# A change to a kernel

A Trainium2 kernel in raw Bass. Each change is traced through the code before it is run; then its result is given, and at the end why.

## The kernel

This version passes the check below. Parts that the changes do not touch are left out, as marked.

~~~python
from contextlib import ExitStack
import concourse.bass as bass
from concourse import mybir
P = 128
TILES = 8
SLOTS = 4
GROUP = P * TILES
WIN = 2 * P
F32 = mybir.dt.float32
BF16 = mybir.dt.bfloat16
FP8 = mybir.dt.float8e4
I32 = mybir.dt.int32
# ... lines 13 to 20 left out
CAP = 32
QB4 = P // CAP
NSRC = (18, 16, 16, 16, 16, 16)
NTILE = (18, 16, 16, 16, 16, 17)
OVR = 1
def build(nc, x, src, dst, edge_attr, edge_weight, W1, b1, W2, b2, W3, b3, L2_W, L2_b,
          L3_W, L3_b, gamma, beta, out):
    N, D = x.shape
# ... lines 29 to 32 left out
    NB = -(-N // P)
    NFULL = N // P
    NREST = N - NFULL * P
    GFULL = E // GROUP
    EREST = E - GFULL * GROUP
    TP = EREST // TILES
    NG = -(-E // GROUP)
# ... lines 40 to 44 left out
    NGRP = -(-NB // QB4)
    NSB = NB + 1
    SLOTW = NGRP * NSB
    NBATCH = len(NSRC)
    FIRST_TILE = [sum(NTILE[:b]) for b in range(NBATCH)]
    G_COLS = [n * P // 4 for n in NSRC]
    BATCH_COLS = [g + n * P // 2 for g, n in zip(G_COLS, NTILE)]
    BATCH_AT = [sum(BATCH_COLS[:b]) for b in range(NBATCH)]
    ROW_COLS = sum(BATCH_COLS)
    KEYS = 2 * NB
    ctx = ExitStack()
    with ctx:
# ... lines 57 to 67 left out
            def local(name):
                if name not in names:
                    names[name] = held.enter_context(nc.semaphore(name))
                return names[name]
# ... lines 72 to 74 left out
        wslot = sb("wslot", [P, SLOTW])
# ... lines 76 to 87 left out
        ov_rows = sb("ov_rows", [P, OVR, D])
# ... lines 89 to 99 left out
        A_END = 30144
        assert A_MSG + SLOTS * TILES * D <= A_END
        arena = sb("arena", [P, A_END])
        def part(at, n, dt=F32):
            return arena[:, at:at + n] if dt == F32 else arena[:, at:at + n].bitcast(dt)
# ... lines 105 to 116 left out
        src_lo = sb("src_lo", [P, NG + 1, TILES])
        src_hi = sb("src_hi", [P, NG + 1, TILES])
# ... lines 119 to 126 left out
        banks = pb("banks", [P, 8, 512])
# ... lines 128 to 130 left out
        table = nc.dram_tensor("node_table", (NB * P, D), F32).ap()
        table_v = table.rearrange("(p b) f -> p b f", p=P)
        in_order = nc.dram_tensor("node_rows", ((NB + 1) * P, D), F32).ap()
        gs = nc.dram_tensor("onehots", (NGRP * P, ROW_COLS), F32).ap()
# ... lines 135 to 325 left out
        CHUNKS = -(-NG * TILES // P)
# ... lines 327 to 345 left out
        held, local = stage()
# ... lines 347 to 352 left out
        with nc.Block() as block:
# ... lines 354 to 402 left out
            def _(act):
                act.wait_ge(hi_turned, 1)
                for c in range(0, CHUNKS, 4):
                    n, rows = min(4, CHUNKS - c), min(P, NG * TILES - c * P)
# ... lines 407 to 418 left out
        with nc.Block() as block:
# ... lines 420 to 432 left out
            def _(dve):
# ... lines 434 to 447 left out
                def turn(t, last):
                    for j in range(4):
                        g = t * 4 + j
                        if j < 3:
                            make(g + 1, t, j + 1)
                        elif not last:
                            make(g + 1, t + 1, 0)
                        weight(g, j)
# ... lines 456 to 522 left out
            def _(pool):
                pool.sem_inc(cell_kept, 2)
                with pool.Fori(0, NT4) as t:
                    for j in range(4):
# ... lines 527 to 529 left out
                        here = in_cell[:, bass.ds(blk, 2)]
# ... lines 531 to 624 left out
        def aggregate_block(weighted):
            TG = SLOTS
            turns = NG // TG
            idx_ready, hot_ready, gathered, summed = (slot_sems(f"agg_{n}") for n in ("idx", "onehot", "gathered", "summed"))
            step, window, taken, added, scaled, high, rest, middle, parts_ready = (
                sem(f"agg_{n}") for n in ("step", "window", "slot_taken", "added", "scaled", "high", "rest", "middle", "parts"))
            nstep = 2 if weighted else 1
            with nc.Block() as block:
                def at(t, j):
# ... lines 634 to 654 left out
                def _(pool):
# ... lines 656 to 660 left out
                    def gather(u, k):
                        pool.indirect_dma_start(
                            out=msg[:, u, k, :], out_offset=None, in_=table,
                            in_offset=bass.IndirectOffsetOnAxis(ap=idx[:, u, k:k + 1], axis=0),
                        ).then_inc(gathered[u], 16)
# ... lines 666 to 671 left out
                def _(dve):
# ... lines 673 to 688 left out
                    def add_sums(t, j):
                        l, u, n = at(t, j)
                        blk = dve.value_load(base_blk[0:1, bass.ds(l, 1)], min_val=0, max_val=NB - 1)
                        here = acc[:, bass.ds(blk * D, 2 * D)].rearrange("p (a f) -> p a f", a=2)
# ... lines 693 to 734 left out
        def count_sources():
            keys = onehot_b[:, 0, :, 0:2 * P].rearrange("p k (a e) -> p k a e", a=2)
            held, local = stage()
# ... lines 738 to 760 left out
        accD_raw = arena[:, 0:NGRP * QB4 * D]
        accD = accD_raw[:, 0:NB * D].rearrange("p (b f) -> p b f", f=D)
# ... lines 763 to 790 left out
        def place_slots():
            held, local = stage()
# ... lines 793 to 801 left out
            with nc.Block() as block:
# ... lines 803 to 819 left out
                def _(dve):
# ... lines 821 to 837 left out
                    def add_slots(g, u):
                        blk = dve.value_load(base_blk[0:1, bass.ds(g, 1)], min_val=0, max_val=NB - 1)
                        here = slots[:, bass.ds(blk * NSB, NSB)]
                        dve.wait_ge(summed, g + 3)
                        dve.wait_ge(placed, g + 3)
                        nc.vector.tensor_tensor(here, here, banks[:, u, 0:NSB], ALU.add).then_inc(placed, 1)
# ... lines 844 to 851 left out
                    def turn(g, u, more):
                        if more:
                            make_rows(g + 2, u)
                        add_slots(g, u)
                        if more:
                            make_values(g + 2, u)
                            make_tiles(g + 2, u)
# ... lines 859 to 888 left out
            with nc.Block() as block:
                def move(eng, v):
                    n = 0
                    for q in range(QB4):
                        rows = slice(q * CAP, (q + 1) * CAP)
                        for h in range(2):
                            frm = slots_v[(v * 2 + h) * CAP:(v * 2 + h + 1) * CAP, :, :, :]
                            to = plane[v * 2 + h].rearrange("p (d s) -> p d s", s=NSB)[rows, :, :]
                            if h == 0:
                                eng.dma_start(to, frm[:, :, q, :]).then_inc(moved, 16)
                            elif q:
                                eng.dma_start(to, frm[:, :, q - 1, :]).then_inc(moved, 16)
                            else:
                                eng.dma_start(to[:, 1:NGRP, :], frm[:, 0:NGRP - 1, QB4 - 1, :]).then_inc(moved, 16)
# ... lines 903 to 911 left out
                def _(dve):
                    nc.vector.memset(plane[1][0:CAP, 0:NSB], 0.0).then_inc(m_zero, 1)
                    nc.vector.memset(plane[3][0:CAP, 0:NSB], 0.0).then_inc(m_zero, 1)
# ... lines 915 to 919 left out
                    dve.wait_ge(moved, 16 * 4 * QB4)
# ... lines 921 to 967 left out
            with nc.Block() as block:
                @block.vector
                def _(dve):
                    nc.vector.memset(degrees, 0.0).then_inc(deg_zero, 1)
                    with dve.Fori(0, NGRP) as d:
                        for b in range(NBATCH):
                            at = bass.ds(d * NSB + FIRST_TILE[b], NTILE[b])
# ... lines 975 to 977 left out
                            by_tile_inner(src_tiles(b), lo_b[:, at]).then_inc(src_hot, 1)
                            if b != ACT_B:
                                dve.wait_ge(sent[b], d * 16 + 16)
                                by_tile_outer(s_part(b), dst_b[:, at]).then_inc(s_hot, 1)
# ... lines 982 to 984 left out
                def _(pe):
# ... lines 986 to 988 left out
                    with pe.Fori(0, NGRP) as d:
                        for b in range(NBATCH):
                            pe.wait_ge(src_hot, d * NBATCH + (b + 1))
                            pe.wait_ge(g_kept, d * NBATCH + (b + 1))
                            for i in range(NSRC[b]):
                                s = FIRST_TILE[b] + i
                                nc.tensor.matmul(degrees[:, s:s + 1], src_tiles(b)[:, :, i], ones_b[:, 0:1], start=False, stop=True,
                                                 skip_group_check=True)
                            if NTILE[b] > NSRC[b]:
                                nc.tensor.matmul(degrees, src_tiles(b)[:, :, NSRC[b]], hi_hot, start=False, stop=True, skip_group_check=True)
                            for i in range(NSRC[b]):
# ... lines 1000 to 1002 left out
                def _(act):
                    act.sem_inc(s_hot_a, 1)
                    with act.Fori(0, NGRP) as d:
                        act.wait_ge(s_hot_a, d + 1)
                        act.sem_inc(sent_seen, 1)
                        nc.scalar.activation(neg_key, dst_key[:, bass.ds(d * NSB + FIRST_TILE[ACT_B], NTILE[ACT_B])], ACT.Copy, scale=-1.0).then_inc(negated, 1)
                        act.wait_ge(negated, d + 1)
                        act.sem_inc(sent_seen, 1)
                        for b in range(NBATCH):
                            for i in range(b * 3, min(b * 3 + 3, NTILE[ACT_B])):
# ... lines 1013 to 1017 left out
                            g_part = packed[:, BATCH_AT[b]:BATCH_AT[b] + G_COLS[b]].bitcast(FP8)
                            for i in range(0, NSRC[b], 8):
                                n = min(8, NSRC[b] - i)
                                m = nc.scalar.copy(g_part[:, i * P:(i + n) * P], turned[b % 2][:, i * P:(i + n) * P], saturate=True)
                            m.then_inc(g_kept, 1)
                        act.wait_ge(s_far, d * NBATCH + NBATCH)
                        act.sem_inc(sent_seen, 1)
                        nc.scalar.activation(s_part(ACT_B), far, ACT.Relu, bias=1.0, scale=-1.0).then_inc(s_hot_a, 1)
                @block.sync
                def _(sp):
                    for b in range(NBATCH):
                        sp.sem_inc(sent[b], 16)
                    with sp.Fori(0, NGRP) as d:
                        for b in range(NBATCH):
                            sp.wait_ge(g_kept, d * NBATCH + (b + 3))
                            sp.sem_inc(both_seen, 1)
                            if b == ACT_B:
                                sp.wait_ge(s_hot_a, d + 2)
                            else:
                                sp.wait_ge(s_hot, d * (NBATCH - 1) + (b + 1))
                            sp.sem_inc(both_seen, 1)
                            sp.dma_start(gs[bass.ds(d * P, P), BATCH_AT[b]:BATCH_AT[b] + BATCH_COLS[b]],
                                         packed[:, BATCH_AT[b]:BATCH_AT[b] + BATCH_COLS[b]]).then_inc(sent[b], 16)
                    for b in range(NBATCH):
                        sp.wait_ge(sent[b], 16 * NGRP + 16)
# ... lines 1043 to 1065 stand in the diff
            rest_low, rest_top = (x_rest.bitcast(BF16).rearrange("p (n two) -> p n two", two=2)[:, :, i] for i in range(2))
            acc_top = accD_raw.bitcast(BF16).rearrange("p (n two) -> p n two", two=2)[:, :, 1]
# ... lines 1068 to 1139 stand in the diff
                        with act.Fori(1, NGRP - 1) as d:
                            turn(d + h * NGRP, h, False, False)
                        turn(h * NGRP + NGRP - 1, h, h + 1 < hops, False)
                @block.gpsimd
                def _(pool):
                    def add_up(g, d, c):
                        here = accD_raw[:, bass.ds(d * (QB4 * D), QB4 * D)].rearrange("p (q f) -> p q f", q=QB4)
                        start = frm[:, bass.ds(d * (QB4 * D), QB4 * D)].rearrange("p (q f) -> p q f", q=QB4)
                        sums = group_sums[:, :].rearrange("p (q f) -> p q f", q=QB4)[:, :, SUM_PARTS[c]]
                        if c == 0:
                            pool.wait_ge(evac, g + 2)
# ... lines 1151 to 1166 stand in the diff
                        nc.gpsimd.tensor_copy(idx_now[:, 0:1], idx_ov[:, bass.ds(d, 1)]).then_inc(ov_picked, 1)
                    def gather_overflow(g, h):
                        if h:
                            pool.wait_ge(x_stored, 32 * h)
                            pool.sem_inc(ov_seen, 1)
                        pool.wait_ge(ov_done, g + OVR)
                        pool.sem_inc(ov_seen, 1)
                        pool.wait_ge(ov_picked, g + 1)
                        pool.sem_inc(ov_seen, 1)
                        pool.indirect_dma_start(
                            out=ov_rows[:, 0, :], out_offset=None, in_=table,
                            in_offset=bass.IndirectOffsetOnAxis(ap=idx_now[:, 0:1], axis=0),
                        ).then_inc(ov_in, 16)
# ... lines 1180 to 1205 stand in the diff
                    nc.gpsimd.tensor_copy(idx_now[:, 0:1], idx_ov[:, 0:1]).then_inc(ov_picked, 1)
                    for h in range(hops):
                        turn(h * NGRP, 0, h)
                        with pool.Fori(1, NGRP) as d:
                            turn(d + h * NGRP, d, h)
                @block.vector
                def _(dve):
                    def split_x(b):
# ... lines 1214 to 1309 stand in the diff
                spmm(x_raw, accD_raw, 1)
            with nc.Else():
                aggregate_all(False)
        start_hop()
        with nc.If(fast_ok == 1):
            place_slots()
            with nc.Block() as block:
                @block.vector
                def _(dve):
                    nc.vector.memset(accD_raw[:, NB * D:NGRP * QB4 * D], 0.0)
            spmm(xc_raw, f01_raw, HOPS)
            with nc.Block() as block:
                @block.vector
                def _(dve):
                    nc.vector.tensor_copy(fcur, accD)
        with nc.Else():
            with nc.Fori(0, HOPS):
                aggregate_all(True)
                end_hop()
            count_sources()
        x_again, x_in_again = sem("x_again"), sem("x_in_again")
        with nc.Block() as block:
            @block.vector
            def _(dve):
# ... lines 1334 to 1336 left out
                nc.vector.memset(wslot[:, :], 1.0)
# ... lines 1338 to 1344 left out
        def layernorm(x, y, to):
            step, sq, rt = sem("ln_step"), sem("ln_squared"), sem("ln_root")
            with nc.Block() as block:
                @block.vector
                def _(dve):
# ... lines 1350 to 1355 left out
                    link(nc.vector.tensor_tensor(to, x, y, ALU.add))
                    link(nc.vector.tensor_reduce(s1[:, :], to, AX, ALU.add))
# ... lines 1358 to 1366 left out
                def _(act):
                    act.wait_ge(step, 4)
                    nc.scalar.activation(tmp[:, :, :], to, ACT.Square).then_inc(sq, 1)
# ... lines 1370 to 1373 left out
        def store_both(frm):
            s, r = sem("table_stored_again"), sem("rows_stored")
            with nc.Block() as block:
                @block.sync
                def _(sp):
                    sp.dma_start(table_v, frm).then_inc(s, 16)
# ... lines 1380 to 1385 left out
        def store_table(frm):
            s = sem("table_stored_again")
            with nc.Block() as block:
                @block.sync
                def _(sp):
                    sp.dma_start(table_v, frm).then_inc(s, 16)
# ... lines 1392 to 1395 left out
        HD = D + 1
# ... lines 1397 to 1399 left out
        AT = SLOTS * TILES * KS
        HT = AT + SLOTS * TILES * DE
        rows = f01_raw[:, 0:AT].rearrange("p (u k f) -> p u k f", u=SLOTS, k=TILES)
# ... lines 1403 to 1409 left out
        hot = l1_part(SLOTS * TILES * P // 2, BF16).rearrange("p (u k n) -> p u k n", u=SLOTS, k=TILES)
# ... lines 1411 to 1415 left out
        rest = l1_part(2 * TILES * D).rearrange("p (q k f) -> p q k f", q=2, k=TILES)
# ... lines 1417 to 1434 left out
        gathered, attr_in, dst_in, xwin_in, idx_ready = (slot_sems(f"l1_{n}") for n in ("gathered", "attr", "dst", "xwin", "idx"))
# ... lines 1436 to 1449 left out
        def half_steps(eng, step, looped, last):
            def turn(q0, g0, t0):
                for i in range(QT):
                    step(i, lambda lag: (q0(i - lag), g0((i - lag) // 2), t0((i - lag) // QT)))
# ... lines 1454 to 1466 left out
        with nc.Fori(0, sweeps1):
            with nc.Block() as block:
                @block.sync
                def _(sp):
# ... lines 1471 to 1474 left out
                    def load_xwin(g, u, free):
                        at = sp.value_load(first_at[0:1, bass.ds(g, 1)], min_val=0, max_val=NB * P - 1)
                        when(sp, transposed, free)
                        sp.dma_start(xwin[:, u, :], in_order[bass.ds(at, P), :]).then_inc(xwin_in[u], 16)
# ... lines 1479 to 1493 left out
                    for u in range(SLOTS):
                        g = (NT - 1) * SLOTS + u
                        at, p = (g, P) if g < GFULL else (g, TP) if g == GFULL and TP else (0, P if GFULL else TP)
# ... lines 1497 to 1500 left out
                def _(pool):
                    with pool.Fori(0, NT) as t:
                        for u in range(SLOTS):
# ... lines 1504 to 1506 left out
                            for k in range(TILES):
# ... lines 1508 to 1510 left out
                                ).then_inc(gathered[u], 16)
                @block.scalar
                def _(act):
                    def set_indices(g, u):
                        nc.scalar.copy(idx[:, u, :], src_i[:, bass.ds(g, 1), :].rearrange("p a k -> p (a k)")).then_inc(idx_ready[u], 1)
                    for u in range(SLOTS):
                        set_indices(u, u)
                    def step(i, at):
                        q3, g3, q2, g2, q1, (q, g, t) = at(L_MAP)[0], at(L_MAP)[1], at(L_LIN2)[0], at(L_LIN2)[1], at(L_LIN1)[0], at(0)
                        now, w, r = i % 2, (i - L_MAP) // 2 % NPARTS, (i - L_MAP) // 2 % 2
                        if live(q3) and now:
                            when(act, mapped, g3 + 1)
                            when(act, summed, g3 - (NPARTS - 1))
                            nc.scalar.copy(parts[:, w, :, 0:D], psM).then_inc(hi_ready, 1)
# ... lines 1525 to 1528 left out
                        if live(q3) and now:
                            when(act, rest_ready, g3 + 1)
                            nc.scalar.copy(parts[:, w, :, HD:HD + D], rest[:, r, :, :]).then_inc(mid_ready, 1)
# ... lines 1532 to 1543 left out
                def _(dve):
# ... lines 1545 to 1588 left out
                    def step(i, at):
# ... lines 1590 to 1605 left out
                        if live(done[0]) and now:
# ... lines 1607 to 1611 left out
                            here = acc[:, bass.ds(blk * HD, 2 * HD)].rearrange("p (a f) -> p a f", a=2)
# ... lines 1613 to 1726 left out
        def between_sums():
            held, local = stage()
# ... lines 1729 to 1744 left out
            with nc.Block() as block:
                @block.vector
                def _(dve):
                    n = [0]
                    def done(ins):
# ... lines 1750 to 1836 left out
                def _(pe):
                    def turn(i):
                        which, c = JOBS[i]
                        at = (tmp, xc)[which]
                        pe.wait_ge(given, i + 1)
                        if i >= 2:
                            pe.wait_ge(kept, i - 1)
                        for k in range(PAIRS):
                            b = c * CB + 2 * k
                            m = nc.tensor.transpose(banks[0:2 * D, 2 * (i % 2) + k // 4, k % 4 * P:(k % 4 + 1) * P],
                                                    at[:, b:b + 2, :].rearrange("p b f -> p (b f)"), ident[:, :])
                        m.then_inc(turned, 1)
# ... lines 1849 to 1907 left out
        store = sem("out_stored")
# ... lines 1909 to 1917 left out
def kernel(**inputs):
# ... lines 1919 to 1924 left out
    for name in _INS:
        a = np.ascontiguousarray(inputs[name])
        arrays[f"in_{name}"] = a
        args.append(nc.dram_tensor(f"in_{name}", a.shape, mb.dt.from_np(a.dtype), kind="ExternalInput").ap())
# ... lines 1929 to 1931 left out
~~~

## The check

Each version is built for the chip and then run in the instruction-level simulator with its race detector on. The run must end, and the outputs must be finite and agree with the reference within bounds. A version can fail by a data race, a semaphore race, a deadlock, NaN or inf, wrong values, a read of memory that it has not written, or a refusal by the build. The simulator fills memory that was never written with NaN and refuses most reads of bytes that still belong to an earlier tile.

## Change 1, to the kernel above

~~~diff
--- before.py
+++ after.py
@@ -1043,23 +1043,38 @@
             clear([negated, s_far, s_hot_a, deg_zero, sent_seen, both_seen, src_hot, turned_done, g_kept, s_hot, *sent])
             held.close()
         group_sums = sb("group_sums", [P, QB4 * 3 * D])
-        MT = max(NTILE)
         PW = 3 * D // 2
         x_rest = part(4800, 4800)
         next_rest = part(9600, 4800)
         MP_AT, RING_AT = 14400, 19776
-        mp = part(MP_AT, 3 * MT * PW).rearrange("p (r t w) -> p r t w", r=3, t=MT)
-        mp_b = part(MP_AT, 3 * MT * PW, BF16).rearrange("p (r t w) -> p r t w", r=3, t=MT)
-        mp_rest = mp[:, :, :, D // 2:PW]
-        mp_high = mp_b[:, :, :, 0:D]
-        mp_low, mp_mid = (mp_b[:, :, :, D + i:3 * D:2] for i in range(2))
-        ring = [part(RING_AT + b * max(BATCH_COLS), BATCH_COLS[b]) for b in range(NBATCH)]
-        assert MP_AT + 3 * MT * PW <= RING_AT and RING_AT + NBATCH * max(BATCH_COLS) <= A_END
+        FIRST, SECOND = range(NBATCH // 2), range(NBATCH // 2, NBATCH)
+        assert NBATCH % 2 == 0 and NTILE[2] * PW <= (NG + 1) * TILES and NTILE[3] * PW <= (NG + 1) * TILES
+        mp_words, mp_at = [], MP_AT
+        for b in range(NBATCH):
+            words = NTILE[b] * PW
+            if b in (2, 3):
+                mp_words.append((src_lo, src_hi)[b - 2].rearrange("p g k -> p (g k)")[:, 0:words])
+            else:
+                mp_words.append(part(mp_at, words))
+                mp_at += words
+        assert mp_at <= RING_AT
+        mp = [w.rearrange("p (t w) -> p t w", w=PW) for w in mp_words]
+        mp_b = [w.bitcast(BF16).rearrange("p (t w) -> p t w", w=2 * PW) for w in mp_words]
+        mp_rest = [m[:, :, D // 2:PW] for m in mp]
+        mp_high = [m[:, :, 0:D] for m in mp_b]
+        mp_low, mp_mid = ([m[:, :, D + i:3 * D:2] for m in mp_b] for i in range(2))
+        S_COLS = [n * P // 2 for n in NTILE]
+        G_AT = [RING_AT + sum(G_COLS[:b]) for b in range(NBATCH)]
+        S_AT = [RING_AT + sum(G_COLS) + sum(S_COLS[:b]) for b in range(NBATCH)]
+        g_ring = [part(G_AT[b], G_COLS[b], FP8) for b in range(NBATCH)]
+        s_ring = [part(S_AT[b], S_COLS[b], BF16) for b in range(NBATCH)]
+        assert RING_AT + ROW_COLS <= A_END
         SUM_PARTS = (slice(0, D), slice(D, 3 * D, 2), slice(D + 1, 3 * D, 2))
-        X_AHEAD = 2
+        X_AHEAD = NBATCH // 2
         LATE = NBATCH - 1
         EARLY_GROUPS = -(-FIRST_TILE[LATE] // QB4)
-        assert EARLY_GROUPS < NGRP - 3
+        LAST_TILE = (NGRP - 1) * QB4
+        assert EARLY_GROUPS < NGRP - 3 and LAST_TILE > FIRST_TILE[LATE]
         def spmm(x_raw, frm, hops):
             held, local = stage()
             x_top = x_raw.bitcast(BF16).rearrange("p (n two) -> p n two", two=2)[:, :, 1]
@@ -1068,72 +1083,94 @@
             next_low, next_top = (next_rest.bitcast(BF16).rearrange("p (n two) -> p n two", two=2)[:, :, i] for i in range(2))
             x_resting, x_ready, x_stored, x_moved, rest_moved, next_resting, next_split = (
                 local(f"mul_{n}") for n in ("x_rest", "x_ready", "x_stored", "x_moved", "rest_moved", "next_rest", "next_split"))
-            last_added, added_up, add_seen, top_seen, top_done, slot_seen, ov_seen, g_seen, ov_picked, g_done, s_done, m_done, r_done, lo_done, evac, ov_done, move_seen, split_seen = (
-                local(f"mul_{n}") for n in ("last_added", "added_up", "add_seen", "top_seen", "top_done", "slot_seen", "overflow_seen", "gather_seen", "overflow_picked", "gathered", "scattered", "weighted", "rest", "low", "evacuated", "overflow", "move_seen", "split_seen"))
-            ring_in = [local(f"mul_ring_in{b}") for b in range(NBATCH)]
+            last_added, added_up, add_seen, top_seen, top_done, slot_seen, ov_seen, g_seen, ov_picked, g_done, s_done, m_done, evac, ov_done, move_seen = (
+                local(f"mul_{n}") for n in ("last_added", "added_up", "add_seen", "top_seen", "top_done", "slot_seen", "overflow_seen", "gather_seen", "overflow_picked", "gathered", "scattered", "weighted", "evacuated", "overflow", "move_seen"))
+            g_in, s_in, r_done, lo_done = ([local(f"mul_{n}{b}") for b in range(NBATCH)] for n in ("gather_in", "scatter_in", "rest", "low"))
             ov_in = local("mul_ov_in")
             def batch(b):
                 return slice(FIRST_TILE[b] * D, (FIRST_TILE[b] + NSRC[b]) * D)
-            def bank_tiles(b, h):
-                n = NTILE[b] - NSRC[b] if h == 1 else 0
+            before_last = slice(FIRST_TILE[LATE] * D, LAST_TILE * D)
+            last_rows = slice(LAST_TILE * D, NB * D)
+            MOVES = NBATCH + 1
+            def half_tiles(b, i):
+                n = NTILE[b] - NSRC[b] if i == 1 else 0
                 per = NSRC[b] // 2
-                return slice(h * per, h * per + per + n), banks[:, 2 * (b % 2) + h, 0:(per + n) * D].rearrange("p (t f) -> p t f", f=D)
+                return slice(i * per, i * per + per + n), banks[:, 2 * (b % 2) + i, 0:(per + n) * D].rearrange("p (t f) -> p t f", f=D)
             with nc.Block() as block:
                 @block.sync
                 def _(sp):
-                    def fetch(g, d, b):
+                    def fetch_gather(g, d, b):
                         if not isinstance(g, int) or g > 0:
-                            sp.wait_ge(s_done, g * NBATCH + (b - NBATCH + 1 + 3))
+                            sp.wait_ge(g_done, g * (2 * NBATCH) + (2 * b + 2 - 2 * NBATCH))
                             sp.sem_inc(slot_seen, 1)
-                        sp.dma_start(ring[b], gs[bass.ds(d * P, P), BATCH_AT[b]:BATCH_AT[b] + BATCH_COLS[b]]).then_inc(ring_in[b], 16)
-                    def store(h, first, last, groups):
+                        sp.dma_start(g_ring[b].bitcast(F32), gs[bass.ds(d * P, P), BATCH_AT[b]:BATCH_AT[b] + G_COLS[b]]).then_inc(g_in[b], 16)
+                    def fetch_scatter(g, d, b):
+                        if not isinstance(g, int) or g > 0:
+                            sp.wait_ge(s_done, g * NBATCH + (b + 1 - NBATCH))
+                            sp.sem_inc(slot_seen, 1)
+                        sp.dma_start(s_ring[b].bitcast(F32), gs[bass.ds(d * P, P), BATCH_AT[b] + G_COLS[b]:BATCH_AT[b] + BATCH_COLS[b]]).then_inc(s_in[b], 16)
+                    def turn(g, d, before):
+                        for b in FIRST:
+                            fetch_gather(g, d, b)
+                        if before is not None:
+                            for b in SECOND:
+                                fetch_scatter(g - 1, before, b)
+                        for b in SECOND:
+                            fetch_gather(g, d, b)
+                        for b in FIRST:
+                            fetch_scatter(g, d, b)
+                    def store_early(h):
                         sp.wait_ge(ov_in, 16 * h * NGRP)
                         sp.sem_inc(slot_seen, 1)
-                        sp.wait_ge(added_up, 3 * ((h - 1) * NGRP + groups + 1))
+                        sp.wait_ge(added_up, 3 * h * NGRP)
                         sp.sem_inc(slot_seen, 1)
-                        sp.dma_start(table_v[:, first:last, :], accD[:, first:last, :]).then_inc(x_stored, 16)
+                        sp.dma_start(table_v[:, 0:LAST_TILE, :], accD[:, 0:LAST_TILE, :]).then_inc(x_stored, 16)
                     for h in range(hops):
-                        for b in range(NBATCH):
-                            fetch(h * NGRP, 0, b)
-                            if h and b == 1:
-                                store(h, 0, FIRST_TILE[LATE], EARLY_GROUPS)
-                        for b in range(NBATCH):
-                            fetch(h * NGRP + 1, 1, b)
+                        turn(h * NGRP, 0, NGRP - 1 if h else None)
+                        if h:
+                            store_early(h)
+                        turn(h * NGRP + 1, 1, 0)
                         with sp.Fori(2, NGRP) as d:
-                            for b in range(NBATCH):
-                                fetch(d + h * NGRP, d, b)
+                            turn(d + h * NGRP, d, d - 1)
+                    for b in SECOND:
+                        fetch_scatter(hops * NGRP - 1, NGRP - 1, b)
                 @block.scalar
                 def _(act):
                     def copy_sums(g):
-                        act.wait_ge(s_done, g * NBATCH + 3)
-                        act.wait_ge(added_up, g * 3)
+                        act.wait_ge(s_done, g * NBATCH + NBATCH)
+                        act.sem_inc(top_seen, 1)
+                        act.wait_ge(added_up, g * 3 + 3)
                         act.sem_inc(top_seen, 1)
                         nc.scalar.copy(group_sums[:, :].rearrange("p (q f) -> p q f", q=QB4), banks[:, 4:8, 0:3 * D]).then_inc(evac, 1)
-                    def move(h, b, groups):
-                        act.wait_ge(added_up, 3 * (h * NGRP + groups + 1))
+                    def move(cols, groups):
+                        act.wait_ge(added_up, 3 * (groups + 1))
                         act.sem_inc(move_seen, 1)
-                        nc.scalar.copy(x_raw[:, batch(b)], accD_raw[:, batch(b)]).then_inc(x_moved, 1)
+                        nc.scalar.copy(x_raw[:, cols], accD_raw[:, cols]).then_inc(x_moved, 1)
                     def turn(g, h, leaves, enters):
                         for b in range(NBATCH):
-                            n = g * NBATCH + b
-                            if enters and b == 3:
-                                move(h - 1, LATE, NGRP)
-                                act.wait_ge(ov_in, 16 * h * NGRP)
-                                act.sem_inc(move_seen, 1)
-                                act.dma_start(table_v[:, FIRST_TILE[LATE]:NB, :], accD[:, FIRST_TILE[LATE]:NB, :]).then_inc(x_stored, 16)
-                            act.wait_ge(s_done, n + 1)
-                            act.sem_inc(top_seen, 1)
+                            if not isinstance(g, int) or g > 0:
+                                act.wait_ge(s_done, g * NBATCH + (b + 1 - NBATCH))
+                                act.sem_inc(top_seen, 1)
                             for i in range(2):
-                                tiles, bank = bank_tiles(b, i)
+                                tiles, bank = half_tiles(b, i)
                                 if NTILE[b] > NSRC[b] and i == 1:
                                     act.wait_ge(ov_done, g + (1 + OVR))
                                     act.sem_inc(top_seen, 1)
-                                act.wait_ge(m_done, n * 2 + (i + 1))
-                                nc.scalar.copy(mp_high[:, b % 3, tiles, :], bank).then_inc(top_done, 1)
-                                if b == 1 and i == 0 and (not isinstance(g, int) or g > 0):
-                                    copy_sums(g)
+                                act.wait_ge(m_done, g * (2 * NBATCH) + (2 * b + i + 1))
+                                nc.scalar.copy(mp_high[b][:, tiles, :], bank).then_inc(top_done, 1)
                             if leaves and b != LATE:
-                                move(h, b, EARLY_GROUPS)
+                                move(batch(b), h * NGRP + EARLY_GROUPS)
+                            if enters and b == 0:
+                                move(before_last, g - 1)
+                            if b == FIRST[-1]:
+                                if enters:
+                                    act.wait_ge(ov_in, 16 * h * NGRP)
+                                    act.sem_inc(move_seen, 1)
+                                    act.wait_ge(added_up, 3 * g + 3)
+                                    act.sem_inc(move_seen, 1)
+                                    act.dma_start(table_v[:, LAST_TILE:NB, :], accD[:, LAST_TILE:NB, :]).then_inc(x_stored, 16)
+                                elif not isinstance(g, int) or g > 0:
+                                    copy_sums(g - 1)
                     act.sem_inc(evac, 1)
                     for h in range(hops):
                         turn(h * NGRP, h, False, h > 0)
@@ -1151,16 +1188,6 @@
                         pool.wait_ge(added_up, g * 3 + (c + 3))
                         pool.sem_inc(add_seen, 1)
                         nc.gpsimd.tensor_tensor(here, here if c else start, sums, ALU.add).then_inc(added_up, 1)
-                    def split_rest(g, d):
-                        cols = bass.ds(d * (QB4 * D), QB4 * D)
-                        pool.wait_ge(added_up, g * 3 + 6)
-                        pool.sem_inc(split_seen, 1)
-                        nc.gpsimd.tensor_tensor(next_rest[:, cols], accD_raw[:, cols], acc_top[:, cols], ALU.subtract).then_inc(next_resting, 1)
-                    def split_low(g, d):
-                        cols = bass.ds(d * (QB4 * D), QB4 * D)
-                        pool.wait_ge(next_resting, g + 1)
-                        pool.sem_inc(split_seen, 1)
-                        nc.gpsimd.tensor_tensor(next_low[:, cols], next_rest[:, cols], next_top[:, cols], ALU.subtract).then_inc(next_split, 1)
                     def pick_overflow(g, d):
                         pool.wait_ge(ov_in, g * 16)
                         pool.sem_inc(ov_seen, 1)
@@ -1180,26 +1207,17 @@
                     def turn(g, d, h):
                         opens = isinstance(d, int) and d == 0
                         for b in range(NBATCH):
-                            pool.wait_ge(r_done, (g * NBATCH + b) * 2 + 6)
-                            nc.gpsimd.tensor_tensor(mp_low[:, b % 3, 0:NTILE[b], :], mp_rest[:, b % 3, 0:NTILE[b], :],
-                                                    mp_mid[:, b % 3, 0:NTILE[b], :], ALU.subtract).then_inc(lo_done, 1)
-                            if opens and h and b == 1:
+                            pool.wait_ge(r_done[b], g * 2 + 4)
+                            nc.gpsimd.tensor_tensor(mp_low[b], mp_rest[b], mp_mid[b], ALU.subtract).then_inc(lo_done[b], 1)
+                            if b == (2 if opens and h else 0):
+                                gather_overflow(g, h if opens else 0)
+                            if not opens and b == FIRST[-1]:
+                                if h:
+                                    pool.wait_ge(x_moved, MOVES * h)
+                                    pool.sem_inc(add_seen, 1)
                                 for c in range(3):
-                                    add_up(g - 1, NGRP - 1, c)
-                            if b == (3 if opens else 0):
-                                gather_overflow(g, h if opens else 0)
-                            if not opens and b == 1 and h:
-                                pool.wait_ge(x_moved, NBATCH * h)
-                                pool.sem_inc(add_seen, 1)
-                                pool.wait_ge(rest_moved, NBATCH * h)
-                                pool.sem_inc(add_seen, 1)
-                            if not opens and 1 <= b <= 3:
-                                add_up(g - 1, d - 1, b - 1)
-                            if not opens and h + 1 < hops and b == 4:
-                                split_rest(g - 1, d - 1)
-                            if not opens and h + 1 < hops and b == 5:
-                                split_low(g - 1, d - 1)
-                            if b == 5:
+                                    add_up(g - 1, d - 1, c)
+                            if b == LATE:
                                 pick_overflow(g + 1, d + 1)
                     pool.sem_inc(added_up, 3)
                     pool.sem_inc(ov_done, OVR)
@@ -1214,96 +1232,123 @@
                         nc.vector.tensor_tensor(x_rest[:, batch(b)], x_raw[:, batch(b)], x_top[:, batch(b)], ALU.subtract).then_inc(x_resting, 1)
                         dve.wait_ge(x_resting, b + 1)
                         nc.vector.tensor_tensor(rest_low[:, batch(b)], x_rest[:, batch(b)], rest_top[:, batch(b)], ALU.subtract).then_inc(x_ready, 1)
-                    def split_next(g, d):
+                    def split_next(g, d, h):
                         cols = bass.ds(d * (QB4 * D), QB4 * D)
+                        n = g - h
+                        if h:
+                            dve.wait_ge(rest_moved, MOVES * h)
+                            dve.sem_inc(move_seen, 1)
                         dve.wait_ge(added_up, g * 3 + 6)
                         nc.vector.tensor_tensor(next_rest[:, cols], accD_raw[:, cols], acc_top[:, cols], ALU.subtract).then_inc(next_resting, 1)
-                        dve.wait_ge(next_resting, g + 1)
+                        dve.wait_ge(next_resting, n + 1)
                         nc.vector.tensor_tensor(next_low[:, cols], next_rest[:, cols], next_top[:, cols], ALU.subtract).then_inc(next_split, 1)
-                    def move(h, b, groups):
-                        dve.wait_ge(next_split, h * NGRP + groups)
-                        nc.vector.tensor_copy(x_rest[:, batch(b)], next_rest[:, batch(b)]).then_inc(rest_moved, 1)
+                    def move(cols, h, groups):
+                        dve.wait_ge(next_split, h * (NGRP - 1) + groups)
+                        nc.vector.tensor_copy(x_rest[:, cols], next_rest[:, cols]).then_inc(rest_moved, 1)
+                    def add_last(g, done, n):
+                        last = slice((NGRP - 1) * QB4 * D, NGRP * QB4 * D)
+                        here, start = (v[:, last].rearrange("p (q f) -> p q f", q=QB4) for v in (accD_raw, frm))
+                        dve.wait_ge(s_done, g * NBATCH + NBATCH)
+                        for c in range(3):
+                            nc.vector.tensor_tensor(here, here if c else start, banks[:, 4:8, SUM_PARTS[c]], ALU.add).then_inc(done, 1)
+                            dve.wait_ge(done, n + c + 1)
+                    def enter(g, h):
+                        dve.wait_ge(added_up, 3 * g)
+                        add_last(g - 1, added_up, 3 * g)
+                        dve.sem_inc(evac, 1)
+                        nc.vector.tensor_tensor(x_rest[:, last_rows], accD_raw[:, last_rows], acc_top[:, last_rows], ALU.subtract).then_inc(rest_moved, 1)
+                        nc.vector.tensor_copy(x_raw[:, last_rows], accD_raw[:, last_rows]).then_inc(x_moved, 1)
+                        dve.wait_ge(rest_moved, MOVES * h)
+                        nc.vector.tensor_tensor(rest_low[:, last_rows], x_rest[:, last_rows], rest_top[:, last_rows], ALU.subtract).then_inc(next_resting, 1)
                     def turn(g, d, h, leaves, enters):
                         for b in range(NBATCH):
-                            n = g * NBATCH + b
-                            r, half, e = b % 3, NSRC[b] // 2, NTILE[b]
-                            at = d * NSB + FIRST_TILE[b]
-                            if enters and b == 3:
-                                split_next(g - 1, NGRP - 1)
-                                move(h - 1, LATE, NGRP)
-                            dve.wait_ge(g_done, n + 1)
-                            if leaves and b != LATE:
-                                move(h, b, EARLY_GROUPS)
+                            half, at = NSRC[b] // 2, d * NSB + FIRST_TILE[b]
+                            if enters and b == SECOND[0]:
+                                enter(g, h)
                             if h == 0 and isinstance(d, int) and d == 0 and X_AHEAD + b < NBATCH:
                                 split_x(X_AHEAD + b)
-                            if e > NSRC[b]:
-                                dve.wait_ge(ov_in, g * 16 + 16)
-                                nc.vector.tensor_scalar(banks[:, 2 * (b % 2) + 1, half * D:(half + 1) * D], ov_rows[:, 0, :],
-                                                        wslot[:, bass.ds(at + NSRC[b], 1)], None, ALU.mult).then_inc(ov_done, 1)
                             for i in range(2):
+                                dve.wait_ge(g_done, g * (2 * NBATCH) + (2 * b + i + 1))
+                                if NTILE[b] > NSRC[b] and i == 1:
+                                    dve.sem_inc(move_seen, 1)
+                                    dve.wait_ge(ov_in, g * 16 + 16)
+                                    nc.vector.tensor_scalar(banks[:, 2 * (b % 2) + 1, half * D:(half + 1) * D], ov_rows[:, 0, :],
+                                                            wslot[:, bass.ds(at + NSRC[b], 1)], None, ALU.mult).then_inc(ov_done, 1)
                                 bank = banks[:, 2 * (b % 2) + i, 0:half * D].rearrange("p (t f) -> p t f", f=D)
                                 w = wslot[:, bass.ds(at + i * half, half)].unsqueeze(2).broadcast_to([P, half, D])
                                 nc.vector.tensor_tensor(bank, bank, w, ALU.mult).then_inc(m_done, 1)
                             for i in range(2):
-                                tiles, bank = bank_tiles(b, i)
-                                dve.wait_ge(top_done, n * 2 + (i + 1))
-                                nc.vector.tensor_tensor(mp_rest[:, r, tiles, :], bank, mp_high[:, r, tiles, :], ALU.subtract).then_inc(r_done, 1)
+                                tiles, bank = half_tiles(b, i)
+                                dve.wait_ge(top_done, g * (2 * NBATCH) + (2 * b + i + 1))
+                                nc.vector.tensor_tensor(mp_rest[b][:, tiles, :], bank, mp_high[b][:, tiles, :], ALU.subtract).then_inc(r_done[b], 1)
+                            if leaves and b != LATE:
+                                move(batch(b), h, EARLY_GROUPS)
+                            if enters and b == 0:
+                                move(before_last, h - 1, NGRP - 1)
+                        if (not isinstance(d, int) or d > 0) and h + 1 < hops:
+                            split_next(g - 1, d - 1, h)
                     for b in range(X_AHEAD):
                         split_x(b)
-                    dve.sem_inc(r_done, 4)
+                    for s in r_done:
+                        dve.sem_inc(s, 2)
                     for h in range(hops):
                         turn(h * NGRP, 0, h, False, h > 0)
                         with dve.Fori(1, NGRP - 1) as d:
                             turn(d + h * NGRP, d, h, False, False)
                         turn(h * NGRP + NGRP - 1, NGRP - 1, h, h + 1 < hops, False)
-                    dve.wait_ge(s_done, hops * NGRP * NBATCH + 3)
-                    last = slice((NGRP - 1) * QB4 * D, NGRP * QB4 * D)
-                    here, start = (v[:, last].rearrange("p (q f) -> p q f", q=QB4) for v in (accD_raw, frm))
-                    for c in range(3):
-                        nc.vector.tensor_tensor(here, here if c else start, banks[:, 4:8, SUM_PARTS[c]], ALU.add).then_inc(last_added, 1)
-                        dve.wait_ge(last_added, c + 1)
+                    add_last(hops * NGRP - 1, last_added, 0)
                 @block.tensor
                 def _(pe):
                     def gather(g, b):
-                        pe.wait_ge(ring_in[b], g * 16 + 16)
-                        pe.wait_ge(r_done, (g * NBATCH + (b + 1)) * 2)
+                        pe.wait_ge(g_in[b], g * 16 + 16)
                         pe.sem_inc(g_seen, 1)
-                        hot = ring[b][:, 0:G_COLS[b]].bitcast(FP8)
                         half = NSRC[b] // 2
+                        freed, turns = (b - 2) % NBATCH, 0 if b >= 2 else -1
                         for i in range(NSRC[b]):
                             s = FIRST_TILE[b] + i
                             cols = slice(s * D, (s + 1) * D)
                             to = banks[:, 2 * (b % 2) + i // half, i % half * D:(i % half + 1) * D]
+                            if i % half == 0:
+                                pe.wait_ge(r_done[freed], (g + turns) * 2 + (2 + i // half + 1))
                             for c, x_part in enumerate((x_top[:, cols], rest_top[:, cols], rest_low[:, cols])):
-                                m = nc.tensor.matmul(to, hot[:, i * P:(i + 1) * P], x_part, start=c == 0, stop=c == 2)
-                        m.then_inc(g_done, 1)
+                                m = nc.tensor.matmul(to, g_ring[b][:, i * P:(i + 1) * P], x_part, start=c == 0, stop=c == 2)
+                            if i % half == half - 1:
+                                m.then_inc(g_done, 1)
                     def scatter(g, b):
-                        n = g * NBATCH + b
-                        pe.wait_ge(lo_done, n + 1)
+                        pe.wait_ge(s_in[b], g * 16 + 16)
+                        pe.sem_inc(g_seen, 1)
                         if b == 0:
                             pe.wait_ge(evac, g + 1)
-                        hot = ring[b][:, G_COLS[b]:BATCH_COLS[b]].bitcast(BF16)
+                            pe.sem_inc(g_seen, 1)
+                        pe.wait_ge(lo_done[b], g + 1)
                         for i in range(NTILE[b]):
                             for q in range(QB4):
                                 rows = slice(q * CAP, (q + 1) * CAP)
-                                m = nc.tensor.matmul(banks[:, 4 + q, 0:3 * D], hot[rows, i * P:(i + 1) * P], mp_b[rows, b % 3, i, :],
+                                m = nc.tensor.matmul(banks[:, 4 + q, 0:3 * D], s_ring[b][rows, i * P:(i + 1) * P], mp_b[b][rows, i, :],
                                                      start=b == 0 and i == 0, stop=b == NBATCH - 1 and i == NTILE[b] - 1)
                         m.then_inc(s_done, 1)
                     groups = hops * NGRP
-                    pe.sem_inc(s_done, 3)
-                    pe.wait_ge(x_ready, X_AHEAD)
-                    gather(0, 0)
-                    gather(0, 1)
+                    for b in FIRST:
+                        pe.wait_ge(x_ready, b + 1)
+                        pe.sem_inc(g_seen, 1)
+                        gather(0, b)
+                    for b in SECOND:
+                        gather(0, b)
+                    for b in FIRST:
+                        scatter(0, b)
                     with pe.Fori(0, groups - 1) as g:
-                        for b in range(NBATCH):
-                            gather(g + (b + 2) // NBATCH, (b + 2) % NBATCH)
+                        for b in FIRST:
+                            gather(g + 1, b)
+                        for b in SECOND:
                             scatter(g, b)
-                    for b in range(NBATCH):
-                        if b + 2 < NBATCH:
-                            gather(groups - 1, b + 2)
+                        for b in SECOND:
+                            gather(g + 1, b)
+                        for b in FIRST:
+                            scatter(g + 1, b)
+                    for b in SECOND:
                         scatter(groups - 1, b)
             clear([x_resting, x_ready, x_stored, x_moved, rest_moved, next_resting, next_split, last_added, added_up, add_seen, top_seen, top_done, slot_seen,
-                   ov_seen, g_seen, ov_picked, g_done, s_done, m_done, r_done, lo_done, evac, ov_done, split_seen, move_seen, *ring_in], [ov_in])
+                   ov_seen, g_seen, ov_picked, g_done, s_done, m_done, evac, ov_done, move_seen, *r_done, *lo_done, *g_in, *s_in], [ov_in])
             held.close()
         def aggregate_counted(x_raw):
             with nc.If(fast_ok == 1):
~~~

### Trace

1. The diff, in order.
 - Layout: the three rotating `mp` slots become six per-batch buffers, batches 2 and 3 in `src_lo` and `src_hi`. `ring` splits into `g_ring` and `s_ring`. `X_AHEAD` becomes 3, and `LAST_TILE` is added.
 - Semaphores: `r_done` and `lo_done` become per batch, `ring_in` becomes `g_in` and `s_in`, and `split_seen` goes.
 - SP: separate gather and scatter fetches, and `store_early`.
 - ACT: new slot waits, `copy_sums(g - 1)`, moves by columns, and the late table store.
 - Pool: the two split functions go and the adds are grouped.
 - DVE: `split_next` with `n = g - h`, plus `add_last` and `enter`.
 - PE: half-batch gather credits, and the order FIRST gather, SECOND scatter, SECOND gather, FIRST scatter.
 - The `clear` list.

2. Sizes. NTILE sums to 99 = NSB, so NB = 98 and NGRP = 25. The 4800-column parts then fit D = 48, so PW = 72. The arena `mp` parts take 1296+1152+1152+1224 = 4824 words, and 14400+4824 = 19224 ≤ 19776. ROW_COLS = 3136+6336 = 9472, and 19776+9472 = 29248 ≤ 30144. `src_lo` and `src_hi` must hold 1152 words each; an assert checks it, and E is not printed. `place_slots` precedes the first `spmm` and `count_sources` stands in the other branch. Any other later readers of `src_lo` would be in omitted lines, so nothing is concluded about them.

3. Fetches. `fetch_gather` waits g_done ≥ 12g+2b+2-12, the end of gather(g-1,b). `fetch_scatter` waits s_done ≥ 6g+b+1-6, the end of scatter(g-1,b). PE makes these increments in that numeric order. Each `g_in[b]` and `s_in[b]` therefore has one DMA in flight, which meets the Trainium skill's warning in "DMA: Bandwidth & Descriptors" about shared DMA counts. SP's order matches PE's, so no fetch sits behind one that PE needs later.

4. Can a gather overwrite a bank still being read? At g=0, b=0, freed=4 and the waits are r_done[4] ≥ 1 and 2; `dve.sem_inc(s, 2)` supplies both. At g=1 they are 3 and 4, the halves of batch 4 in group 0. At b=2 freed=0 and the wait at g=0 is 3, a real half. Batch 5's second half includes the overflow tile at columns 384:432 of bank 3, and gather(g+1,1) waits for r_done[5]'s second half. DVE, ACT and PE stay on different banks through `g_done`, `m_done`, `top_done` and `r_done`. This closes.

5. `mp` reuse. ACT writes `mp_high[b]` after scatter(g-1,b). Pool waits r_done[b] ≥ 2g+4, that is preset 2 plus two per group. PE waits lo_done[b] ≥ g+1. All are consistent at g=0, 12 and 24.

6. Sums across a hop. ACT presets evac to 1 and copies groups 0..23, giving 25; `enter` adds one, giving 26, which is what scatter(25,0) needs. added_up is preset to 3 and Pool's 24 groups bring it to 75. `enter` waits 75, adds 1 three times with waits 76, 77, 78, and Pool's next `add_up(25,0,0)` waits 78. The two incrementers are ordered by those waits.

7. Is there a cycle at the hop boundary? `enter` needs scatter(24,5), which needs gather(25,0..2). Those need r_done[4] and r_done[5] of group 24 and r_done[0] of group 25, all earlier on DVE. ACT's late store needs 78 from `enter`, and `enter` needs nothing later from ACT. Pool's `x_stored` wait of 32 comes after batch 2 of the opening turn, when its group 24 work is finished. SP's `store_early` waits added_up 75. No cycle.

8. Moves. Per hop, rest_moved gains 5 batch moves, one `before_last` and one in `enter`: 7 = MOVES. x_moved gains 6 on ACT and one on DVE: also 7. next_split gains 24 per hop, matching `h * (NGRP - 1) + groups`. Gather(25,5) waits for r_done[3] of group 25, which DVE issues after `enter`. These agree.

9. next_resting is counted in the same way. `split_next` has
`nc.vector.tensor_tensor(next_rest[:, cols], ...).then_inc(next_resting, 1)`
`dve.wait_ge(next_resting, n + 1)`
with `n = g - h`. Hop 0 runs it for d=1..24 with g=0..23, waits 1..24, and has counts 0..23 before its own write. Each wait there needs its own write.

10. Does anything else increment that semaphore? Yes, `enter` ends with `rest_low[:, last_rows], ... .then_inc(next_resting, 1)`, raising it from 24 to 25 in the opening turn of hop 1. The first split of hop 1 is called at d=1 with g=25, so n = 25-1 = 24 and its wait is 25. That count can be there before the new write of `next_rest`, whose own increment gives 26. At d=12 the count before the write is 25+11 = 36 and the wait is g-h+1 = 36; at d=24 both are 48. The wait is one short on every trip.

11. What is left unordered? The next instruction reads `next_rest` and `next_top`, the same columns, on the same engine, and writes `next_low` inside them. The Trainium skill's "VectorE: DVE Perf Modes" says DRAIN does not make a same-engine read-after-write safe without a semaphore. No instruction stands between the pair. Could the earlier added_up wait cover it? It orders Pool's sums, not the DVE write of `next_rest`. Could next_resting's other increment still be pending? Even then the wait would be met by the wrong completion in queue order. In either case the read of the fresh write is not guarded.

12. When does this run? `split_next` needs `h + 1 < hops`, so h=1 needs hops ≥ 3. The weighted call uses `spmm(xc_raw, f01_raw, HOPS)`, and HOPS is set in an omitted line. With HOPS of 1 or 2 the short wait is never reached. The code is written for general hops (`MOVES * h`, `32 * h`), yet the number cannot be read off.

13. Remaining places. `split_x(3..5)` runs at batches 0..2 of the first turn, and gathers (0,3..5) wait r_done[1], [2] and [3], which come after them. The overflow's `tensor_scalar` waits g_done for the second half and ov_in 16g+16. ACT's ov_done wait of g+2 equals the preset 1 plus g+1. The `clear` list names every new list of semaphores. All new vector and scalar compute operands sit in SBUF or PSUM, and Pool's compute only touches SBUF.

14. Weighing. The printed counts close except next_resting, which is one short from the second hop on and leaves a DVE read-after-write on `next_rest` without order. It is certain on every schedule once HOPS is at least 3, and absent below that. The forecast is a data race on `next_rest`, with the unprinted HOPS as the main doubt.

Verdict before the run: it fails with a data race (chance of passing: 29 in 100).

### Result

The version failed with a data race.

~~~text
RaceCondition: Single-core race (core 0)
READ(arena) without proper synchronization with prior op WRITE(arena) which is DVE instruction #2610, but this READ is only synchronized with DVE instructions through #2607.
Prior Instruction I-8175 : DVE TensorTensor out=[dt.float32@arena_set:R[DVE_tmp_8196][[30144, 128], [1, 192]]] in=[dt.float32@arena_set:R[DVE_tmp_8182][[30144, 128], [1, 192]], dt.bfloat16@arena_set:R[DVE_tmp_8190][[60288, 128], [2, 192]]] op=AluOpType.subtract  update:S[mul_next_rest]++1
Current Instruction I-8199 : DVE TensorTensor out=[dt.bfloat16@arena_set:R[DVE_tmp_8210][[60288, 128], [2, 192]]] in=[dt.float32@arena_set:R[DVE_tmp_8196][[30144, 128], [1, 192]], dt.bfloat16@arena_set:R[DVE_tmp_8204][[60288, 128], [2, 192]]] op=AluOpType.subtract  update:S[mul_next_split]++1
~~~

## Trying a fix

Steps 9 to 11 found this fault. #2610 (I-8175) is `split_next`'s write of `next_rest`, raising `mul_next_rest`; I-8199 writes `next_low` under `n + 1`, which omits `enter`'s increments. At least g + 1 is needed. #2607 fits the turn's last `m_done` instruction, seen through `top_done`.

~~~diff
--- before.py
+++ after.py
@@ -1235,5 +1235,4 @@
                     def split_next(g, d, h):
                         cols = bass.ds(d * (QB4 * D), QB4 * D)
-                        n = g - h
                         if h:
                             dve.wait_ge(rest_moved, MOVES * h)
@@ -1241,5 +1240,5 @@
                         dve.wait_ge(added_up, g * 3 + 6)
                         nc.vector.tensor_tensor(next_rest[:, cols], accD_raw[:, cols], acc_top[:, cols], ALU.subtract).then_inc(next_resting, 1)
-                        dve.wait_ge(next_resting, n + 1)
+                        dve.wait_ge(next_resting, g + 1)
                         nc.vector.tensor_tensor(next_low[:, cols], next_rest[:, cols], next_top[:, cols], ALU.subtract).then_inc(next_split, 1)
                     def move(cols, h, groups):
~~~

Each hop adds 24 increments by splits and each entered hop one by `enter`, so before the split numbered g the count is g: 25 at the first split of hop 1, 36 at d=12, 50 at the first of hop 2. The wait for g + 1 then always needs the new write and is always reachable. `next_split` keeps its counts, and no space changes. The remaining risk is a fault later in the run that this race hid, such as at the second hop boundary, whose printed counts close. Chance of passing: 83 in 100.

The patched version passed the check.

The pass confirms that the wait for `g + 1` closes the race; the patched version was not run on a chip. It cures the fault: each `next_low` subtract now waits for its own `next_rest` write, which adds no order beyond that need. It gives up none of the change. The forecast's "Each hop adds 24 increments by splits" is false for the last hop: `h + 1 < hops` skips them.

## Why change 1 failed

The deciding rule is in the Trainium skill's "VectorE: DVE Perf Modes": DRAIN does not make a same-engine read-after-write safe, so where only a wait stands between the write and the read, as here, that wait must need the write's own increment. Before the change `next_resting` rose once per group, 25 for each hop but the last, and both waits asked for `g + 1`. After it, 24 splits and one `enter` still make 25, but the wait takes the hop number `h` off. A chip is exposed; whether this full-width, same-order read returns stale data there was not run.

The trace in hindsight. Steps 9 to 11 decided it: the increment in `enter`, the wait that an older count already meets, and the unguarded read.

Step 14 is false in "one short from the second hop on". That holds for h=1 only; at h=2 the first split has g=50, waits for 49 and has 50 before its write, where 51 is needed, so it is two short. That hop splits only if HOPS is at least 4.

Step 8 is false for the last hop in "next_split gains 24 per hop", since that hop does not split. No wait depends on it.

Step 12 left HOPS open. Since hop 0's waits are exact, the failure implies that a later hop splits, so HOPS is at least 3. The pass shows no second fault behind the first.

To carry over. When a change adds or moves an increment of a semaphore, or alters the count of a wait on it, recompute every wait on that semaphore for the first and the later trips of each outer loop, and check that the count before the guarded write is still below the wait. A same-engine VectorE write and read need that wait too, where nothing else orders them.
